# A change to a kernel

A Trainium2 kernel in Tile for eight cores. Each change is traced through the code before it is run; then its result is given, and at the end why.

## The inputs

From the reference program:

~~~python
kernel_name = 'mk_seq_postln_d1_jaxref_r8_66d5f3'
~~~

The reference program's inputs, by name, type and shape, before any split over the cores:

~~~text
L0_attn_x: bfloat16 [2, 2048, 128]
L0_attn_ln_gamma: bfloat16 [128]
L0_attn_ln_beta: bfloat16 [128]
L0_attn_in_proj_w: bfloat16 [512, 128]
L0_attn_conv_w: bfloat16 [256, 1, 4]
L0_attn_conv_b: bfloat16 [256]
L0_attn_x_proj_w: bfloat16 [96, 256]
L0_attn_dt_proj_w: bfloat16 [256, 64]
L0_attn_dt_proj_b: bfloat16 [256]
L0_attn_A_log: bfloat16 [256, 16]
L0_attn_D: bfloat16 [256]
L0_attn_out_proj_w: bfloat16 [128, 256]
L0_ffn_Wg: bfloat16 [128, 8]
L0_ffn_bg: bfloat16 [8]
L0_ffn_W1: bfloat16 [8, 128, 512]
L0_ffn_b1: bfloat16 [8, 512]
L0_ffn_W2: bfloat16 [8, 512, 128]
L0_ffn_b2: bfloat16 [8, 128]
~~~

## The kernel

This version passes the check below.

~~~python
import numpy as np
import ml_dtypes
import concourse.bass as bass
import concourse.tile as tile
from concourse import mybir
F32 = mybir.dt.float32
BF = mybir.dt.bfloat16
HF = mybir.dt.float16
ACTF = mybir.ActivationFunctionType
ALU = mybir.AluOpType
ALL8 = [list(range(8))]
def input_shard_spec():
    return {"L0_attn_x": ("core_a", None, None)}
def _tables():
    un = np.zeros((128, 4, 2, 128))
    red = np.zeros((128, 4, 2, 128))
    for b in range(2):
        for c in range(4):
            for h in range(2):
                for a in range(16):
                    for nh in range(2):
                        src = b * 64 + c * 16 + a
                        dst = nh * 64 + b * 32 + h * 16 + a
                        un[src, c, h, dst] = 1
                        red[dst, c, h, src] = 1
    first = np.zeros((128, 512))
    first[:, 0:128] = np.eye(128)
    first[:, 128:256] = 2 * np.eye(128)
    first[:, 256:320] = np.vstack([np.eye(64), np.eye(64)])
    first[:, 384:512] = np.eye(128, k=-1)
    first[0, 384:511] -= 1
    bf = ml_dtypes.bfloat16
    return first.astype(bf), un.reshape(128, 1024).astype(bf), red.reshape(128, 1024).astype(bf)
def kernel(tc, ins, outs):
    nc = tc.nc
    I = {k.replace("L0_attn_", "").replace("L0_ffn_", "f_"): v for k, v in ins.items()}
    I = {k: v[tuple(slice(None) for _ in v.shape)] for k, v in I.items()}
    out = outs[0][:, :, :]
    first_np, un_np, red_np = _tables()
    t_first = nc.inline_tensor(first_np, name="t_first")
    t_un = nc.inline_tensor(un_np, name="t_un")
    t_red = nc.inline_tensor(red_np, name="t_red")
    t_mask = nc.inline_tensor(np.array([[0.0], [1.0], [1.0], [1.0]], np.float32), name="t_mask")
    pid = nc.sync.partition_id()
    c = pid % 4
    from contextlib import ExitStack
    with ExitStack() as st:
        W = st.enter_context(tc.tile_pool(name="w", bufs=1))
        S = st.enter_context(tc.tile_pool(name="s", bufs=1))
        R = st.enter_context(tc.tile_pool(name="r", bufs=2))
        D = st.enter_context(tc.tile_pool(name="dr", bufs=1, space=bass.MemoryType.DRAM))
        PA = st.enter_context(tc.tile_pool(name="pa", bufs=2, space=bass.MemoryType.PSUM))
        PB = st.enter_context(tc.tile_pool(name="pb", bufs=2, space=bass.MemoryType.PSUM))
        PC = st.enter_context(tc.tile_pool(name="pc", bufs=1, space=bass.MemoryType.PSUM))
        PD = st.enter_context(tc.tile_pool(name="pd", bufs=2, space=bass.MemoryType.PSUM))
        PE_ = st.enter_context(tc.tile_pool(name="pe", bufs=1, space=bass.MemoryType.PSUM))
        xt = S.tile([128, 4, 128], BF, name="xt")
        xh = S.tile([12, 128], BF, name="xh")
        tab = W.tile([128, 512], BF, name="tab")
        w1p = W.tile([128, 8, 512], HF, name="w1p")
        pre = W.tile([128, 2], F32, name="pre")
        eps6 = W.tile([128, 1], F32, name="eps6")
        identb, id2, redA, shift = tab[:, 0:128], tab[:, 128:256], tab[:, 256:384], tab[:, 384:512]
        win = W.tile([128, 2, 2, 128], BF, name="win")
        cw = W.tile([128, 2, 4], BF, name="cw")
        vec = W.tile([128, 8], BF, name="vec")
        xpw = W.tile([96, 256], BF, name="xpw")
        dtw = W.tile([128, 2, 64], BF, name="dtw")
        opw = W.tile([128, 256], BF, name="opw")
        alog = W.tile([128, 8], BF, name="alog")
        unw = W.tile([128, 8, 128], BF, name="unw")
        redw = W.tile([128, 8, 128], BF, name="redw")
        maskt = W.tile([128, 1], F32, name="maskt")
        w1 = W.tile([128, 8, 512], BF, name="w1")
        w2 = W.tile([128, 8, 4, 128], BF, name="w2")
        b2 = W.tile([128, 8, 128], BF, name="b2")
        wg = W.tile([128, 8], BF, name="wg")
        wgf = W.tile([128, 8], F32, name="wgf")
        warm = W.tile([128, 512], BF, name="warm")
        identh = W.tile([128, 128], HF, name="identh")
        identf = W.tile([128, 128], F32, name="identf")
        xperm = W.tile([96, 96], BF, name="xperm")
        vecf = W.tile([128, 8], F32, name="vecf")
        ones_b = W.tile([128, 128], BF, name="ones_b")
        nhalf = W.tile([128, 8], F32, name="nhalf")
        dg = W.tile([128, 8, 128], BF, name="dg")
        wz = W.tile([128, 2, 128], HF, name="wz")
        xpt = W.tile([128, 2, 96], BF, name="xpt")
        dtt = W.tile([64, 2, 128], BF, name="dtt")
        owt = W.tile([128, 2, 128], BF, name="owt")
        A = W.tile([128, 8], F32, name="A")
        st6 = S.tile([128, 5, 6], F32, name="st6")
        mv = S.tile([128, 5, 2], F32, name="mv")
        rstd = S.tile([128, 5], F32, name="rstd")
        hT = S.tile([128, 4, 131], HF, name="hT")
        uc = S.tile([128, 2, 4, 128], HF, name="uc")
        sz = S.tile([128, 2, 4, 128], BF, name="sz")
        xd = S.tile([96, 512], HF, name="xd")
        dd = S.tile([128, 4, 2, 2, 128], BF, name="dd")
        uD = S.tile([128, 2, 4, 128], BF, name="uD")
        NA = 3
        ab = [S.tile([128, 8, 514], F32, name=f"ab{i}") for i in range(NA)]
        dbb = [S.tile([128, 8, 514], BF, name=f"dbb{i}") for i in range(2)]
        hsb = [S.tile([128, 8, 514], BF, name=f"hsb{i}") for i in range(2)]
        bcb = [S.tile([128, 2, 8, 512], HF, name=f"bcb{i}") for i in range(2)]
        zt = ab[2][:, 0:2, 2:514]
        xn = bcb[1][:, 0, 0:2, :].rearrange("p j t -> p (j t)")[:, 0:640].rearrange("p (k t) -> p k t", k=5)
        wconv = bcb[1][:, 1, 0:2, :].rearrange("p h (k d) -> p h k d", k=4)
        rc = [S.tile([128, 2, 2, 128], BF, name=f"rc{k}") for k in range(4)]
        bcd = [D.tile([32, 8, 128], HF, name=f"bcd{k}") for k in range(4)]
        yr = [S.tile([128, 256], BF, name=f"yr{k}") for k in range(4)]
        ev = [D.tile([8, 128, 128], BF, name=f"ev{k}") for k in range(4)]
        x1e = S.tile([128, 4, 129], F32, name="x1e")
        x1 = x1e[:, :, 0:128]
        x1T = S.tile([128, 4, 128], HF, name="x1T")
        acc = S.tile([128, 4, 128], F32, name="acc")
        wgt = S.tile([128, 4, 8], F32, name="wgt")
        fo = S.tile([128, 4, 128], BF, name="fo")
        shared = [t[:] for t in rc + bcd + yr + ev]
        EN = mybir.EngineType
        with tc.collective(replica_groups=ALL8, shared_outs=shared, sems=16) as cc, tc.manual_schedule(
            engines={EN.Pool, EN.DVE, EN.Activation, EN.PE, EN.SP}
        ):
            sm = cc.sems
            x = I["x"]
            ap = bass.AP
            nc.scalar.dma_start(out=cw[:], in_=I["conv_w"].rearrange("(h p) o k -> p h (o k)", p=128))
            nc.scalar.dma_start(out=tab[:], in_=t_first[:, :])
            nc.scalar.dma_start(out=win[:].rearrange("p q h m -> p (q h) m"), in_=I["in_proj_w"].rearrange("(g p) m -> p g m", p=128))
            v0 = x[0, bass.ds(c * 128, 128), :]
            nc.sync.dma_start(
                out=xt[:], in_=ap(v0.tensor, v0.offset, [[128, 128], [512 * 128, 4], [1, 128]], runtime_checks=v0.runtime_checks)
            )
            vh = x[0, bass.ds(c * 128 + 509, 3), :]
            nc.sync.dma_start(
                out=xh[3:12, :], in_=ap(vh.tensor, vh.offset, [[512 * 128, 3], [128, 3], [1, 128]], runtime_checks=vh.runtime_checks)
            )
            nc.sync.dma_start(out=xh[0:3, :], in_=x[0, bass.ds((c * 128 + 2045) % 2048, 3), :])
            nc.scalar.dma_start(out=xpw[:], in_=I["x_proj_w"][:, :])
            nc.scalar.dma_start(out=dtw[:], in_=I["dt_proj_w"].rearrange("(h p) m -> p h m", p=128))
            for i, nm in enumerate(["ln_gamma", "ln_beta"]):
                nc.gpsimd.dma_start(out=vec[:, i : i + 1], in_=I[nm].unsqueeze(1))
            for i, nm in enumerate(["conv_b", "dt_proj_b", "D"]):
                nc.gpsimd.dma_start(out=vec[:, 2 + 2 * i : 4 + 2 * i], in_=I[nm].rearrange("(h p) -> p h", p=128))
            nc.sync.dma_start(out=maskt[:], in_=t_mask[bass.ds(c, 1), :].to_broadcast([128, 1]))
            w2v = I["f_W2"].rearrange("e (q h) d -> h e q d", h=128)
            nc.sync.dma_start(out=unw[:].rearrange("p a b -> p (a b)"), in_=t_un[:, :])
            nc.sync.dma_start(out=w1[:], in_=I["f_W1"].rearrange("e d h -> d e h"))
            nc.sync.dma_start(out=w2[:, 0:4], in_=w2v[:, 0:4])
            for nh in range(2):
                for b in range(2):
                    va = I["A_log"][bass.ds(pid * 16, 16), nh * 8 : nh * 8 + 8]
                    nc.sync.dma_start(
                        out=alog[nh * 64 + b * 32 : nh * 64 + b * 32 + 32, :],
                        in_=ap(va.tensor, va.offset, [[128 * 16, 2], [16, 16], [1, 8]], runtime_checks=va.runtime_checks),
                    )
            nc.scalar.dma_start(out=opw[:], in_=I["out_proj_w"][:, :])
            nc.vector.memset(warm[:], 0.0)
            scr = [PD.tile([128, 512], F32, name="pd")[:]]
            def keep(n):
                for _ in range(n):
                    nc.tensor.matmul(scr[0], warm[:, 0:128], warm[:, 0 : scr[0].shape[-1]], start=scr[0].shape[-1] == 512, stop=scr[0].shape[-1] == 512, skip_group_check=True)
            keep(10)
            nc.gpsimd.memset(nhalf[:], -0.5)
            nc.gpsimd.memset(eps6[:], 1e-6)
            nc.scalar.activation(pre[:, 0:1], warm[:, 0:1], ACTF.Sqrt)
            nc.gpsimd.tensor_copy(vecf[:], vec[:])
            for t in ab:
                nc.gpsimd.memset(t[:, :, 0:2], 0.0)
            for t in dbb:
                nc.gpsimd.memset(t[:, :, 0:2], 0.0)
            nc.gpsimd.memset(ones_b[:], 1.0)
            nc.gpsimd.memset(x1e[:, :, 128:129], 1.0)
            nc.gpsimd.memset(b2[:], 0.0)
            nc.gpsimd.dma_start(out=w1p[127:128], in_=I["f_b1"].unsqueeze(0))
            nc.gpsimd.dma_start(out=wgf[127:128], in_=I["f_bg"].unsqueeze(0))
            nc.vector.tensor_copy(identh[:], identb)
            nc.vector.tensor_copy(identf[:], identb)
            nc.vector.tensor_copy(xperm[:, 0:64], identb[0:96, 0:64])
            nc.vector.tensor_copy(
                xperm[:, 64:96].rearrange("p (n q j) -> p n q j", n=2, q=2),
                identb[0:96, 64:96].rearrange("p (q n j) -> p n q j", n=2, q=2),
            )
            nc.vector.memset(mv[:, 4, :], 1.0)
            nc.vector.tensor_tensor(
                out=dg[:],
                in0=identb.unsqueeze(1).to_broadcast([128, 8, 128]),
                in1=cw[:].rearrange("p h k -> p (h k)").unsqueeze(2).to_broadcast([128, 8, 128]),
                op=ALU.mult,
            )
            for h in range(2):
                ps = PA.tile([128, 4, 128], F32, name="ps")
                nc.tensor.matmul(ps[:], win[:, 0, h, :], dg[:, 4 * h : 4 * h + 4, :], start=True, stop=True)
                if h == 0:
                    nc.scalar.copy(wconv[:, h], ps[:])
            pw_ = PC.tile([128, 4, 128], F32, name="py")
            for h in range(2):
                nc.tensor.matmul(pw_[:, h, :], win[:, 1, h, :], identb, start=True, stop=True)
            for k in range(4):
                nc.vector.bn_stats(st6[:, k, :], xt[:, k, :])
            nc.vector.bn_stats(st6[0:12, 4, :], xh[:])
            for k in range(4):
                nc.vector.bn_aggr(mv[:, k, :], st6[:, k, :])
            nc.vector.bn_aggr(mv[0:12, 4, :], st6[0:12, 4, :])
            nc.scalar.activation(rstd[:], mv[:, :, 1], ACTF.Sqrt, bias=eps6[:, 0:1])
            nc.scalar.copy(wconv[:, 1], ps[:])
            nc.vector.tensor_copy(wz[:], pw_[:, 0:2, :])
            nc.vector.reciprocal(rstd[:], rstd[:])
            pe1 = PE_.tile([128, 4, 128], F32, name="pe")
            for h in range(2):
                nc.tensor.matmul(pe1[:, h, 0:96], xpw[:, h * 128 : h * 128 + 128], xperm[0:96, 0:96], start=True, stop=True)
                nc.tensor.matmul(pe1[0:64, 2 + h, :], dtw[:, h, :], identb, start=True, stop=True)
            for h in range(2):
                nc.tensor.matmul(pw_[:, 2 + h, :], opw[:, h * 128 : h * 128 + 128], identb, start=True, stop=True)
            nc.scalar.copy(xpt[:], pe1[:, 0:2, 0:96])
            nc.scalar.copy(dtt[:], pe1[0:64, 2:4, :])
            nc.scalar.activation(pre[:, 1:2], warm[:, 0:1], ACTF.Silu)
            keep(4)
            for k in range(4):
                nc.vector.tensor_scalar(xn[:, k, :], xt[:, k, :], mv[:, k, 0:1], rstd[:, k : k + 1], ALU.subtract, ALU.mult)
            nc.vector.tensor_scalar(xn[0:12, 4, :], xh[:], mv[0:12, 4, 0:1], rstd[0:12, 4:5], ALU.subtract, ALU.mult)
            nc.vector.tensor_scalar_mul(owt[:], pw_[:, 2:4, :], 0.5)
            ps = PD.tile([128, 4, 128], F32, name="pd")
            for k in range(4):
                nc.tensor.matmul(ps[:, k, :], xn[:, k, :], identh[:], start=True, stop=True)
            ps2 = PE_.tile([128, 512], F32, name="pe")
            nc.tensor.matmul(ps2[:, 0:12], xn[0:12, 4, :], identh[0:12, 0:12], start=True, stop=True)
            keep(4)
            nc.vector.tensor_scalar(hT[:, 0:2, 3:131], ps[:, 0:2], vecf[:, 0:1], vecf[:, 1:2], ALU.mult, ALU.add)
            nc.scalar.activation(hT[:, 2:4, 3:131], ps[:, 2:4], ACTF.Identity, bias=vecf[:, 1:2], scale=vecf[:, 0:1])
            nc.vector.tensor_scalar(
                hT[:, :, 0:3], ps2[:, 0:12].rearrange("p (k t) -> p k t", k=4), vecf[:, 0:1], vecf[:, 1:2], ALU.mult, ALU.add
            )
            nc.vector.tensor_scalar_mul(hT[:, 0, 0:3], hT[:, 0, 0:3], maskt[:, 0:1])
            pz = [PC.tile([128, 512], F32, name="py"), PE_.tile([128, 512], F32, name="pe")]
            px = PD.tile([128, 512], F32, name="pd")
            n0 = n1 = 0
            def send_bc(k):
                return cc.remote_dma_broadcast_einops(
                    bcd[k][:], xd[64:96, k * 128 : k * 128 + 128], remote_sem=sm[k], repeat="R n t -> S n R t"
                )
            def send_rc(k):
                return cc.remote_dma_broadcast_einops(
                    rc[k][:].rearrange("p a b d -> p (a b d)"),
                    dd[:, k].rearrange("p a b d -> p (a b d)"),
                    remote_sem=sm[4 + k],
                    rearrange="R (S a) f -> S (R a) f",
                    sizes={"a": 16},
                )
            for h in range(2):
                nc.tensor.matmul(pz[h][:], wz[:, h, :], hT[:, :, 3:131], start=True, stop=True)
                nc.scalar.activation(zt[:, h], pz[h][:], ACTF.Tanh, scale=0.5)
                nc.vector.scalar_tensor_tensor(
                    sz[:, h].rearrange("p k t -> p (k t)"), zt[:, h], 1.0, pz[h][:], ALU.add, ALU.mult
                )
            pcv = [PA.tile([128, 4, 128], F32, name="ps") for _ in range(2)]
            for i in range(2):
                for h in range(2):
                    for kk in range(4):
                        nc.tensor.matmul(
                            pcv[i][:, 2 * h : 2 * h + 2],
                            wconv[:, h, kk, :],
                            hT[:, 2 * i : 2 * i + 2, kk : kk + 128],
                            start=(kk == 0),
                            stop=(kk == 3),
                        )
            for i in range(2):
                for h in range(2):
                    nc.scalar.activation(uc[:, h, 2 * i : 2 * i + 2], pcv[i][:, 2 * h : 2 * h + 2], ACTF.Silu, bias=vecf[:, 2 + h : 3 + h])
                for h in range(2):
                    nc.tensor.matmul(px[0:96, i * 256 : i * 256 + 256], xpt[:, h, :], uc[:, h, 2 * i : 2 * i + 2], start=(h == 0), stop=(h == 1))
                if i == 0:
                    nc.vector.tensor_copy(xd[64:96, 0:128], px[64:96, 0:128])
                    n0 = send_bc(0)
                nc.vector.tensor_copy(xd[0:64, i * 256 : i * 256 + 256], px[0:64, i * 256 : i * 256 + 256])
            nc.vector.tensor_copy(xd[64:96, 128:512], px[64:96, 128:512])
            for i in range(2):
                ps = PA.tile([128, 4, 128], F32, name="ps")
                for h in range(2):
                    nc.tensor.matmul(ps[:, 2 * h : 2 * h + 2], dtt[:, h, :], xd[0:64, i * 256 : i * 256 + 256], start=True, stop=True)
                for h in range(2):
                    nc.scalar.activation(dd[:, 2 * i : 2 * i + 2, 0, h, :], ps[:, 2 * h : 2 * h + 2], ACTF.Softplus, bias=vecf[:, 4 + h : 5 + h])
                nc.vector.tensor_tensor(
                    out=dd[:, 2 * i : 2 * i + 2, 1, :, :],
                    in0=dd[:, 2 * i : 2 * i + 2, 0, :, :],
                    in1=uc[:, :, 2 * i : 2 * i + 2, :].rearrange("p h k t -> p k h t"),
                    op=ALU.mult,
                )
                for k in (2 * i, 2 * i + 1):
                    n1 = send_rc(k)
                if i == 0:
                    for k in range(1, 4):
                        send_bc(k)
            for k in range(4):
                cc.wait_inc(sm[k], n0, acquire=[bcd[k][:]])
                cc.wait_inc(sm[4 + k], n1, acquire=[rc[k][:]])
            for h in range(2):
                nc.vector.tensor_scalar_mul(uD[:, h], uc[:, h], vecf[:, 6 + h : 7 + h])
            nc.vector.tensor_tensor(out=uD[:], in0=uD[:], in1=sz[:], op=ALU.mult)
            scr[0] = PD.tile([128, 512], F32, name="pd")[:]
            keep(7)
            nc.scalar.activation(A[:], alog[:], ACTF.Exp)
            nc.vector.tensor_scalar_mul(A[:], A[:], -1.0)
            def load_moe():
                nc.sync.dma_start(out=b2[0:1], in_=I["f_b2"].unsqueeze(0))
                nc.sync.dma_start(out=wg[:], in_=I["f_Wg"][:, :])
            def shift_w1(e):
                p = PA.tile([128, 512], F32, name="ps")
                nc.tensor.matmul(p[:], shift, w1[:, e, :], start=True, stop=True)
                nc.scalar.copy(w1p[0:127, e, :], p[0:127])
            def load_bc(k, q, lo=0, hi=8):
                bc = bcb[k % 2]
                for nh in range(2):
                    for b in range(2):
                        p0 = nh * 64 + b * 32
                        src = bcd[k][q * 8 + nh * 16 + lo : q * 8 + nh * 16 + hi, 4 * b : 4 * b + 4, :]
                        src = src.rearrange("n c t -> n (c t)").unsqueeze(0).to_broadcast([32, hi - lo, 512])
                        nc.sync.dma_start(out=bc[p0 : p0 + 32, q, lo:hi], in_=src)
            pdl = {}
            dut = {}
            pdu = {}
            def unperm_u(k):
                pdu[k] = PA.tile([128, 512], F32, name="ps")
                unperm_(k, 1, pdu[k])
                dut[k] = R.tile([128, 512], BF, name="du", bufs=4)
                nc.scalar.copy(dut[k][:], pdu[k][:])
            def unperm_d(k):
                pdl[k] = PB.tile([128, 512], F32, name="pb")
                unperm_(k, 0, pdl[k])
            def unperm_(k, q, pp):
                for c4 in range(4):
                    for h in range(2):
                        nc.tensor.matmul(
                            pp[:, c4 * 128 : c4 * 128 + 128], unw[:, c4 * 2 + h, :], rc[k][:, q, h, :], start=(h == 0), stop=(h == 1)
                        )
            def exp_(n):
                k, j = divmod(n, 8)
                nc.scalar.activation(ab[k % NA][:, j, 2:514], pdl[k][:], ACTF.Exp, scale=A[:, j : j + 1])
            def db(p, eng):
                k, q = divmod(p, 4)
                eng.tensor_tensor(
                    out=dbb[k % 2][:, 2 * q : 2 * q + 2, 2:514],
                    in0=dut[k][:].unsqueeze(1).to_broadcast([128, 2, 512]),
                    in1=bcb[k % 2][:, 0, 2 * q : 2 * q + 2],
                    op=ALU.mult,
                )
            def db1(j):
                nc.vector.tensor_tensor(out=dbb[0][:, j, 2:514], in0=dut[0][:], in1=bcb[0][:, 0, j], op=ALU.mult)
            def col(p):
                k, q = divmod(p, 4)
                if k:
                    f = nc.vector.tensor_copy if k == 1 else nc.scalar.copy
                    f(dbb[k % 2][:, 2 * q : 2 * q + 2, 1:2], hsb[(k - 1) % 2][:, 2 * q : 2 * q + 2, 513:514])
            def scan(n):
                k, j = divmod(n, 8)
                nc.vector.tensor_tensor_scan(hsb[k % 2][:, j], ab[k % NA][:, j], dbb[k % 2][:, j], 0.0, ALU.mult, ALU.add)
            def hc2(n):
                k, j = divmod(n, 8)
                nc.vector.tensor_tensor(
                    out=dbb[k % 2][:, j : j + 2, 2:514], in0=hsb[k % 2][:, j : j + 2, 2:514], in1=bcb[k % 2][:, 1, j : j + 2], op=ALU.mult
                )
            def hcs(ms):
                ms = list(ms)
                while ms:
                    if len(ms) > 1 and ms[1] == ms[0] + 1:
                        hc2(ms[0])
                        ms = ms[2:]
                    else:
                        hc(ms.pop(0), nc.vector)
            def hc(n, eng):
                k, j = divmod(n, 8)
                eng.tensor_tensor(out=dbb[k % 2][:, j, 2:514], in0=hsb[k % 2][:, j, 2:514], in1=bcb[k % 2][:, 1, j], op=ALU.mult)
            py = {}
            cnt = {}
            def red(n):
                k, j = divmod(n, 8)
                i = cnt.get(k, 0)
                cnt[k] = i + 1
                if n >= 29:
                    for h in range(2):
                        for c4 in range(4):
                            nc.tensor.matmul(
                                py[k][:, h * 128 : h * 128 + 128],
                                redw[:, c4 * 2 + h, :],
                                dbb[k % 2][:, j, 2 + c4 * 128 : 2 + c4 * 128 + 128],
                                start=False,
                                stop=(n == 31 and c4 == 3 and h == 1),
                                skip_group_check=True,
                            )
                    if n == 31:
                        ycopy(k, py[k])
                    return
                last = 7 if k < 3 else 4
                if i == 0:
                    py[k] = PC.tile([128, 512], F32, name="py")
                p = py[k]
                nc.tensor.matmul(p[:], redA, dbb[k % 2][:, j, 2:514], start=(i == 0), stop=(i == last))
                if i == last:
                    ya = R.tile([128, 512], BF, name="ya")
                    nc.scalar.copy(ya[:], p[:])
                    py[k] = ya
            def ycopy(k, p):
                ys = R.tile([128, 256], BF, name="ys")
                nc.scalar.copy(ys[:], p[:, 0:256])
                py[k] = ys
            def red2(k):
                p = PA.tile([128, 512], F32, name="ps") if k < 3 else PC.tile([128, 512], F32, name="py")
                for h in range(2):
                    for c4 in range(4):
                        nc.tensor.matmul(
                            p[:, h * 128 : h * 128 + 128],
                            redw[:, c4 * 2 + h, :],
                            py[k][:, c4 * 128 : c4 * 128 + 128],
                            start=(c4 == 0 and h == 0),
                            stop=(k < 3 and c4 == 3 and h == 1),
                            skip_group_check=True,
                        )
                if k == 3:
                    py[k] = p
                    return
                ycopy(k, p)
            def ysend(k):
                n = cc.remote_dma_broadcast_einops(yr[k][:], py[k][:], remote_sem=sm[8 + k], rearrange="R (S a) f -> S (R a) f", sizes={"a": 16})
                cc.wait_inc(sm[8 + k], n, acquire=[yr[k][:]])
            s3 = {}
            ygs = {}
            def s3a(k):
                yg = R.tile([128, 2, 128], BF, name="yg")
                nc.vector.tensor_tensor(out=yg[:], in0=yr[k][:].rearrange("p (h t) -> p h t", h=2), in1=sz[:, :, k, :], op=ALU.mult)
                ygs[k] = yg
            def s3a_pre(k):
                po = PE_.tile([128, 512], F32, name="pe")
                po = po[:, 0:128]
                nc.tensor.matmul(po, id2, xt[:, k, :], start=True, stop=False)
                for h in range(2):
                    nc.tensor.matmul(po, uD[:, h, k, :], owt[:, h, :], start=False, stop=False)
                s3[k] = po
            def s3a_pe(k):
                po, yg = s3[k], ygs[k]
                for h in range(2):
                    nc.tensor.matmul(po, yg[:, h, :], owt[:, h, :], start=False, stop=(h == 1))
                s3[k] = po
            def ln_stats(src):
                s6 = R.tile([128, 6], F32, name="s6")
                m2 = R.tile([128, 2], F32, name="m2")
                nc.vector.bn_stats(s6[:], src)
                nc.vector.bn_aggr(m2[:], s6[:])
                rs = R.tile([128, 1], F32, name="rs")
                nc.vector.tensor_scalar_add(rs[:], m2[:, 1:2], 1e-5)
                nc.gpsimd.tensor_tensor(out=rs[:], in0=rs[:], in1=nhalf[:, 0:1], op=ALU.pow)
                return m2, rs
            def s3b(k):
                s3[k] = (s3[k],) + ln_stats(s3[k])
            def s3c(k):
                po, m2, rs = s3[k]
                nc.vector.tensor_scalar(x1[:, k, :], po, m2[:, 0:1], rs[:, 0:1], ALU.subtract, ALU.mult)
            def s3c_pe(k):
                pt = PE_.tile([128, 512], F32, name="pe")[:, 0:128]
                nc.tensor.transpose(pt, x1e[:, k, 1:129], identf[:])
                x1Tf = R.tile([128, 128], F32, name="x1Tf")
                nc.scalar.copy(x1T[:, k, :], pt)
                nc.scalar.copy(x1Tf[:], pt)
                s3[k] = x1Tf
            def s3c_lg(k):
                x1Tf = s3[k]
                pg = PE_.tile([128, 512], F32, name="pe")
                nc.tensor.matmul(pg[:, 0:8], x1Tf[:], wgf[:], start=True, stop=True)
                s3[k] = pg
            def s3d(k):
                pg = s3[k]
                m8 = R.tile([128, 8], F32, name="m8")
                nc.vector.max(m8[:], pg[:, 0:8])
                nm = R.tile([128, 1], F32, name="nm")
                nc.vector.tensor_scalar_mul(nm[:], m8[:, 0:1], -0.5)
                s3[k] = (pg, m8, nm)
            def s3d_a(k):
                pg, m8, nm = s3[k]
                th = R.tile([128, 8], F32, name="th")
                nc.scalar.activation(th[:], pg[:, 0:8], ACTF.Tanh, bias=nm[:, 0:1], scale=0.5)
                lg = R.tile([128, 8], F32, name="lg")
                nc.scalar.copy(lg[:], pg[:, 0:8])
                pg = lg
                s3[k] = (pg, m8, th)
            def s3e(k):
                pg, m8, th = s3[k]
                dn = R.tile([128, 8], F32, name="dn")
                V = nc.vector
                ops = [
                    lambda: V.tensor_scalar(dn[:], th[:], -1.0, 1.0, ALU.mult, ALU.add),
                    lambda: V.reciprocal(dn[:], dn[:]),
                    lambda: V.scalar_tensor_tensor(ex[:], th[:], 1.0, dn[:], ALU.add, ALU.mult, accum_out=su[:]),
                    lambda: V.reciprocal(su[:], su[:]),
                    lambda: V.scalar_tensor_tensor(ex[:], pg[:, 0:8], m8[:, 1:2], ex[:], ALU.is_ge, ALU.mult),
                    lambda: V.tensor_scalar_mul(wgt[:, k, :], ex[:], su[:, 0:1]),
                ]
                ex = R.tile([128, 8], F32, name="ex")
                su = R.tile([128, 1], F32, name="su")
                drips.extend(ops)
            drips = []
            def drip():
                if drips:
                    drips.pop(0)()
            gts = {}
            pos = {}
            def moe1(k, e):
                moe1_pe(k, e)
                gelu(k, e)
            phs = {}
            def moe1_pe(k, e):
                ph = PA.tile([128, 4, 128], F32, name="ps")
                for q in range(4):
                    nc.tensor.matmul(ph[:, q, :], w1p[:, e, q * 128 : q * 128 + 128], x1T[:, k, :], start=True, stop=True)
                phs[k, e] = ph
            def gelu(k, e):
                ph = phs.pop((k, e))
                g = R.tile([128, 4, 128], BF, name="g", bufs=6)
                nc.scalar.activation(g[:], ph[:], ACTF.Gelu)
                gts[k, e] = g
            banks = []
            accp = []
            scaled = {}
            used = [0]
            owner = {}
            def moe2(k, e):
                if not banks:
                    banks.extend([PD.tile([128, 512], F32, name="pd"), PD.tile([128, 512], F32, name="pd"), PB.tile([128, 512], F32, name="pb")])
                i = used[0] % len(banks)
                if owner.get(i) in pos:
                    moe_dve(*owner[i])
                owner[i] = (k, e)
                po = banks[i][:, 0:128]
                used[0] += 1
                nc.tensor.matmul(po, ones_b[:], b2[:, e, :], start=True, stop=False)
                for q in range(4):
                    nc.tensor.matmul(po, gts[k, e][:, q, :], w2[:, e, q, :], start=False, stop=(q == 3))
                pos[k, e] = po
            def moe_pe(k, e):
                if e < 8:
                    moe1(k, e)
                if e >= 1:
                    moe2(k, e - 1)
            def moe_dve(k, e):
                if (k, e) not in pos:
                    return
                if on_act(k, e):
                    sc = R.tile([128, 128], HF, name="sc", bufs=4)
                    nc.scalar.activation(sc[:], pos.pop((k, e)), ACTF.Identity, scale=wgt[:, k, e : e + 1])
                    scaled[k, e] = sc
                    return
                src = x1[:, k, :] if e == 0 or (k, e) == (1, 4) else acc[:, k, :]
                nc.vector.scalar_tensor_tensor(
                    acc[:, k, :], pos.pop((k, e)), wgt[:, k, e : e + 1], src, ALU.mult, ALU.add
                )
            def on_act(k, e):
                return k == 0 or (k == 1 and e < 4)
            def moe_acc(k, e):
                o = accp[0][:, k * 128 : k * 128 + 128]
                nc.tensor.matmul(o, identh[:], scaled[k, e][:], start=(e == 0), stop=(k == 1 and e == 3), skip_group_check=True)
                if k == 0 and e == 7:
                    nc.tensor.matmul(o, identf[:], x1[:, k, :], start=False, stop=True, skip_group_check=True)
            def facc(k):
                return accp[0][:, k * 128 : k * 128 + 128] if k < 1 else acc[:, k, :]
            def fin_a(k):
                V = nc.vector
                s6 = R.tile([128, 6], F32, name="s6")
                m2 = R.tile([128, 2], F32, name="m2")
                rs = R.tile([128, 1], F32, name="rs")
                def last():
                    V.tensor_scalar_add(rs[:], m2[:, 1:2], 1e-5)
                    nc.gpsimd.tensor_tensor(out=rs[:], in0=rs[:], in1=nhalf[:, 0:1], op=ALU.pow)
                ops = [lambda: V.bn_stats(s6[:], facc(k)), lambda: V.bn_aggr(m2[:], s6[:]), last]
                if k == 1:
                    ops.insert(0, lambda: V.tensor_tensor(out=acc[:, 1, :], in0=acc[:, 1, :], in1=accp[0][:, 128:256], op=ALU.add))
                fins.extend(ops)
                s3[k] = (m2, rs)
            fins = []
            ov = out.rearrange("b (k c p) d -> k b c (p d)", k=4, c=4, p=128)
            def fin_b(k):
                m2, rs = s3[k]
                nc.vector.tensor_scalar(fo[:, k, :], facc(k), m2[:, 0:1], rs[:, 0:1], ALU.subtract, ALU.mult)
            def fin_c(k):
                n = cc.remote_dma_broadcast_einops(ev[k][:], fo[:, k, :], remote_sem=sm[12 + k], repeat="R p f -> S R p f")
                cc.wait_inc(sm[12 + k], n, acquire=[ev[k][:]])
                nc.sync.dma_start(out=ov[k], in_=ev[k][:].rearrange("(b c) p f -> b c (p f)", b=2))
            load_bc(0, 0, 0, 2)
            load_bc(0, 0, 2, 4)
            load_bc(0, 0, 4, 8)
            load_bc(0, 1, 0, 4)
            load_bc(0, 1, 4, 8)
            load_bc(1, 0)
            nc.sync.dma_start(out=redw[:].rearrange("p a b -> p (a b)"), in_=t_red[:, :])
            load_bc(1, 1)
            unperm_u(0)
            unperm_d(0)
            db1(0)
            for n in range(8):
                exp_(n)
                if n == 3:
                    unperm_u(1)
                    unperm_d(1)
            for n in range(8, 16):
                exp_(n)
                if n == 9:
                    unperm_u(2)
                    unperm_d(2)
            for n in range(16, 24):
                exp_(n)
                if n == 17:
                    unperm_u(3)
            load_moe()
            for p in range(1, 4):
                db(p, nc.gpsimd)
            slots = {}
            pslots = {}
            mslots = {}
            def put(n, f, *a):
                slots.setdefault(n, []).append((f, a))
            def putp(n, f, *a):
                pslots.setdefault(n, []).append((f, a))
            for k in range(3):
                putp((12, 20, 27)[k], s3a_pre, k)
            for k, tt in ((0, (13, 14, 15, 17, 18, 18, 19, 19, 20)), (1, (20, 21, 22, 23, 24, 24, 25, 25, 26)), (2, (28, 29, 30, 99, 99, 99, 99, 99, 99))):
                for f, p_, n in zip((s3a, s3a_pe, s3b, s3c, s3c_pe, s3c_lg, s3d, s3d_a, s3e), (0, 1, 0, 0, 1, 1, 0, 1, 0), tt):
                    (putp if p_ else put)(n, f, k)
            seq = [(k, e) for k in range(4) for e in range(8)]
            mcount = {19: 1, 20: 1, 21: 1, 22: 2, 23: 1, 24: 2, 25: 1, 26: 2, 27: 2, 28: 1}
            aslots = {}
            cslots = {}
            i = 0
            for n in sorted(mcount):
                for _ in range(mcount[n]):
                    mslots.setdefault(n, []).append(i)
                    if i >= 2 and on_act(*seq[i - 2]):
                        at = max(n + 1, 23 + 5 * seq[i - 2][0])
                        aslots.setdefault(at, []).append(seq[i - 2])
                        cslots.setdefault(at + 1, []).append(seq[i - 2])
                    i += 1
            def moe_pos(i):
                if i < 32:
                    moe1(*seq[i])
                if i >= 2:
                    moe2(*seq[i - 2])
            on_pool = {1, 8, 16, 20, 24, 25, 26, 27, 28, 30}
            pool_q = []
            dve_q = []
            red_q = []
            for n in range(32):
                k, j = divmod(n, 8)
                for m in [m for m in pool_q if m <= n - 1]:
                    hc(m, nc.gpsimd)
                    pool_q.remove(m)
                if n % 2 == 0 and 4 <= n // 2 + 3 < 16:
                    db(n // 2 + 3, nc.gpsimd)
                if n == 10:
                    unperm_d(3)
                if n % 2 and 4 <= (n + 1) // 2 < 8:
                    col((n + 1) // 2)
                scan(n)
                if n % 2 and 8 <= (n + 5) // 2 < 16:
                    col((n + 5) // 2)
                if n == 0:
                    db1(1)
                    load_bc(2, 0)
                for fs in ((s3d, s3d_a), (s3e,)):
                    for f, a_ in slots.get(n, []) + pslots.get(n, []):
                        if f in fs:
                            f(*a_)
                drip()
                if n == 30:
                    hc(30, nc.gpsimd)
                else:
                    (pool_q if n in on_pool else dve_q).append(n)
                red_q.append(n)
                if j == 7:
                    hcs(dve_q)
                    dve_q = []
                for m in [m for m in red_q if m not in dve_q and m <= n - 3 - (m in on_pool) * (3 if n < 24 else 1) or (n == 30 and m < 29) or (n == 31 and m < 30)]:
                    if m == 29:
                        red2(3)
                    red(m)
                    red_q.remove(m)
                if 10 <= n < 18:
                    exp_(n + 14)
                    shift_w1(n - 10)
                if n == 16:
                    pw = PA.tile([128, 512], F32, name="ps")
                    nc.tensor.matmul(pw[:, 0:8], shift, wg[:], start=True, stop=True)
                    nc.scalar.copy(wgf[0:127], pw[0:127, 0:8])
                if n < 15:
                    keep(2)
                elif n == 15:
                    accp.append(PB.tile([128, 512], F32, name="pb"))
                    nc.tensor.matmul(accp[0][:], warm[:, 0:128], warm[:], start=True, stop=True, skip_group_check=True)
                    scr[0] = accp[0][:, 256:512]
                for f, a_ in pslots.get(n, ()):
                    if f in (s3a_pre, s3a_pe, s3c_pe):
                        f(*a_)
                for k_, e in cslots.get(n, ()):
                    moe_acc(k_, e)
                for k_, e in aslots.get(n, ()):
                    moe_dve(k_, e)
                lgs = [a_ for f, a_ in pslots.get(n, ()) if f is s3c_lg]
                for i in mslots.get(n, ()):
                    moe_pos(i)
                    if lgs:
                        s3c_lg(*lgs.pop())
                for a_ in lgs:
                    s3c_lg(*a_)
                if j == 0 and k >= 1:
                    for m in [m for m in red_q if m < n]:
                        red(m)
                        red_q.remove(m)
                if j == 1 and k >= 1:
                    red2(k - 1)
                for f, a_ in pslots.get(n, ()):
                    if f not in (s3d_a, s3a_pre, s3a_pe, s3c_pe, s3c_lg):
                        f(*a_)
                for f, a_ in slots.get(n, ()):
                    if f not in (s3d, s3e):
                        f(*a_)
                if 15 <= n < 26:
                    keep(2)
                drip()
                lag = 2 if n < 6 else 1
                ms = [m for m in dve_q if m <= n - lag]
                if ms and (len(ms) > 1 or ms[0] + 1 in on_pool or ms[0] <= n - 3 or n >= 29):
                    hcs(ms)
                    dve_q = [m for m in dve_q if m not in ms]
                drip()
                if j == 2 and k >= 1:
                    ysend(k - 1)
                if n == 10:
                    load_bc(2, 1)
                    load_bc(3, 0)
                if n in (13, 15):
                    e = n - 9
                    nc.sync.dma_start(out=w2[:, e : e + 2], in_=w2v[:, e : e + 2])
                if j == 7 and k == 1:
                    load_bc(3, 1)
            s3c(2)
            for m in red_q:
                red(m)
            ysend(3)
            s3c_pe(2)
            fin_a(0)
            while fins:
                fins.pop(0)()
            banks.append(PC.tile([128, 512], F32, name="py"))
            for q in (32, 33):
                for k, e in cslots.get(q, ()):
                    moe_acc(k, e)
                for k, e in aslots.get(q, ()):
                    moe_dve(k, e)
            def m1(i):
                if i < 32:
                    moe1(*seq[i])
            def m2_(i):
                moe2(*seq[i - 2])
            def ms(i):
                if not on_act(*seq[i - 2]):
                    moe_dve(*seq[i - 2])
            def pos_(i):
                m1(i)
                m2_(i)
                ms(i)
            def mix(a_):
                n = min(len(fins), len(drips))
                while drips or fins:
                    if drips:
                        drips.pop(0)()
                    if fins:
                        fins.pop(0)()
            def m1p(i):
                moe1_pe(*seq[i])
            def m1g(i):
                gelu(*seq[i])
            def dr(a_):
                q = drips or fins
                if q:
                    q.pop(0)()
            tail = [
                (m1, 14), (m2_, 14), (s3c_lg, 2), (ms, 14), (m1, 15), (s3d, 2), (m2_, 15), (s3d_a, 2), (ms, 15),
                (m1, 16), (s3a, 3), (s3e, 2), (dr, 0), (m2_, 16), (s3a_pre, 3), (dr, 0), (dr, 0),
                (m1, 17), (s3a_pe, 3), (ms, 16), (dr, 0), (dr, 0), (s3b, 3), (dr, 0), (m2_, 17), (ms, 17),
                (m1, 18), (m2_, 18), (s3c, 3), (ms, 18), (fin_b, 0), (fin_c, 0), (fin_a, 1), (dr, 0),
                (m1, 19), (m2_, 19), (ms, 19), (dr, 0),
                (m1, 20), (s3c_pe, 3), (m2_, 20), (ms, 20), (dr, 0),
                (m1p, 21), (s3c_lg, 3), (m1g, 21), (m2_, 21), (s3d, 3), (dr, 0), (ms, 21),
                (s3d_a, 3), (m1, 22), (m2_, 22), (s3e, 3), (dr, 0), (ms, 22), (dr, 0), (fin_b, 1), (fin_c, 1), (dr, 0),
                (m1, 23), (m2_, 23), (ms, 23), (dr, 0), (m1, 24), (m2_, 24), (dr, 0), (ms, 24), (dr, 0),
                (pos_, 25), (fin_a, 2), (dr, 0), (pos_, 26), (dr, 0),
                (pos_, 27), (dr, 0),
                (pos_, 28), (pos_, 29), (fin_b, 2), (fin_c, 2),
                (pos_, 30), (pos_, 31), (pos_, 32), (pos_, 33),
                (fin_a, 3), (mix, 0), (fin_b, 3), (fin_c, 3),
            ]
            for f, a_ in tail:
                f(a_)
~~~

## The check

Each version is built for the chip and then run in the instruction-level simulator with its race detector on. The run must end, and the outputs must be finite and agree with the reference within bounds. A version can fail by a data race, a semaphore race, a deadlock, NaN or inf, wrong values, a read of memory that it has not written, or a refusal by the build. The simulator fills memory that was never written with NaN and refuses most reads of bytes that still belong to an earlier tile. Tile gives a tile its slot at its first write; tiles of one tag take their slots in the order in which the code first writes them, while other ready work may be reordered; a deadlock over slots is found when the kernel is built.

## Change 1, to the kernel above

~~~diff
--- before.py
+++ after.py
@@ -73,7 +73,7 @@
         maskt = W.tile([128, 1], F32, name="maskt")
         w1 = W.tile([128, 8, 512], BF, name="w1")
         w2 = W.tile([128, 8, 4, 128], BF, name="w2")
-        b2 = W.tile([128, 8, 128], BF, name="b2")
+        b2 = W.tile([8, 128], BF, name="b2")
         wg = W.tile([128, 8], BF, name="wg")
         wgf = W.tile([128, 8], F32, name="wgf")
         warm = W.tile([128, 512], BF, name="warm")
@@ -81,7 +81,6 @@
         identf = W.tile([128, 128], F32, name="identf")
         xperm = W.tile([96, 96], BF, name="xperm")
         vecf = W.tile([128, 8], F32, name="vecf")
-        ones_b = W.tile([128, 128], BF, name="ones_b")
         nhalf = W.tile([128, 8], F32, name="nhalf")
         dg = W.tile([128, 8, 128], BF, name="dg")
         wz = W.tile([128, 2, 128], HF, name="wz")
@@ -115,6 +114,8 @@
         x1T = S.tile([128, 4, 128], HF, name="x1T")
         acc = S.tile([128, 4, 128], F32, name="acc")
         wgt = S.tile([128, 4, 8], F32, name="wgt")
+        wgh = S.tile([128, 4, 8], HF, name="wgh")
+        wTh = S.tile([8, 4, 128], HF, name="wTh")
         fo = S.tile([128, 4, 128], BF, name="fo")
         shared = [t[:] for t in rc + bcd + yr + ev]
         EN = mybir.EngineType
@@ -169,9 +170,7 @@
                 nc.gpsimd.memset(t[:, :, 0:2], 0.0)
             for t in dbb:
                 nc.gpsimd.memset(t[:, :, 0:2], 0.0)
-            nc.gpsimd.memset(ones_b[:], 1.0)
             nc.gpsimd.memset(x1e[:, :, 128:129], 1.0)
-            nc.gpsimd.memset(b2[:], 0.0)
             nc.gpsimd.dma_start(out=w1p[127:128], in_=I["f_b1"].unsqueeze(0))
             nc.gpsimd.dma_start(out=wgf[127:128], in_=I["f_bg"].unsqueeze(0))
             nc.vector.tensor_copy(identh[:], identb)
@@ -302,7 +301,7 @@
             nc.scalar.activation(A[:], alog[:], ACTF.Exp)
             nc.vector.tensor_scalar_mul(A[:], A[:], -1.0)
             def load_moe():
-                nc.sync.dma_start(out=b2[0:1], in_=I["f_b2"].unsqueeze(0))
+                nc.sync.dma_start(out=b2[:], in_=I["f_b2"][:, :])
                 nc.sync.dma_start(out=wg[:], in_=I["f_Wg"][:, :])
             def shift_w1(e):
                 p = PA.tile([128, 512], F32, name="ps")
@@ -492,6 +491,7 @@
                     lambda: V.reciprocal(su[:], su[:]),
                     lambda: V.scalar_tensor_tensor(ex[:], pg[:, 0:8], m8[:, 1:2], ex[:], ALU.is_ge, ALU.mult),
                     lambda: V.tensor_scalar_mul(wgt[:, k, :], ex[:], su[:, 0:1]),
+                    lambda: nc.gpsimd.tensor_copy(wgh[:, k, :], wgt[:, k, :]),
                 ]
                 ex = R.tile([128, 8], F32, name="ex")
                 su = R.tile([128, 1], F32, name="su")
@@ -530,9 +530,8 @@
                 owner[i] = (k, e)
                 po = banks[i][:, 0:128]
                 used[0] += 1
-                nc.tensor.matmul(po, ones_b[:], b2[:, e, :], start=True, stop=False)
                 for q in range(4):
-                    nc.tensor.matmul(po, gts[k, e][:, q, :], w2[:, e, q, :], start=False, stop=(q == 3))
+                    nc.tensor.matmul(po, gts[k, e][:, q, :], w2[:, e, q, :], start=(q == 0), stop=(q == 3))
                 pos[k, e] = po
             def moe_pe(k, e):
                 if e < 8:
@@ -558,6 +557,20 @@
                 nc.tensor.matmul(o, identh[:], scaled[k, e][:], start=(e == 0), stop=(k == 1 and e == 3), skip_group_check=True)
                 if k == 0 and e == 7:
                     nc.tensor.matmul(o, identf[:], x1[:, k, :], start=False, stop=True, skip_group_check=True)
+            pb2 = {}
+            def bias_t(k):
+                pt = PE_.tile([128, 512], F32, name="pe")
+                nc.tensor.matmul(pt[0:8, 0:128], wgh[:, k, :], identh[:], start=True, stop=True)
+                (nc.scalar.copy if k < 2 else nc.vector.tensor_copy)(wTh[:, k, :], pt[0:8, 0:128])
+                pb2[k] = pt
+            def bias_mm(k):
+                if k < 2:
+                    o = accp[0][:, k * 128 : k * 128 + 128]
+                    nc.tensor.matmul(o, wTh[:, k, :], b2[:], start=False, stop=False, skip_group_check=True)
+                else:
+                    nc.tensor.matmul(pb2[k][:, 128:256], wTh[:, k, :], b2[:], start=True, stop=True)
+            def bias_add(k):
+                nc.vector.tensor_tensor(out=acc[:, k, :], in0=acc[:, k, :], in1=pb2[k][:, 128:256], op=ALU.add)
             def facc(k):
                 return accp[0][:, k * 128 : k * 128 + 128] if k < 1 else acc[:, k, :]
             def fin_a(k):
@@ -697,8 +710,12 @@
                         f(*a_)
                 for k_, e in cslots.get(n, ()):
                     moe_acc(k_, e)
+                    if e == 0:
+                        bias_mm(k_)
                 for k_, e in aslots.get(n, ()):
                     moe_dve(k_, e)
+                if n in (22, 27):
+                    bias_t(n // 27)
                 lgs = [a_ for f, a_ in pslots.get(n, ()) if f is s3c_lg]
                 for i in mslots.get(n, ()):
                     moe_pos(i)
@@ -782,15 +799,15 @@
                 (m1, 14), (m2_, 14), (s3c_lg, 2), (ms, 14), (m1, 15), (s3d, 2), (m2_, 15), (s3d_a, 2), (ms, 15),
                 (m1, 16), (s3a, 3), (s3e, 2), (dr, 0), (m2_, 16), (s3a_pre, 3), (dr, 0), (dr, 0),
                 (m1, 17), (s3a_pe, 3), (ms, 16), (dr, 0), (dr, 0), (s3b, 3), (dr, 0), (m2_, 17), (ms, 17),
-                (m1, 18), (m2_, 18), (s3c, 3), (ms, 18), (fin_b, 0), (fin_c, 0), (fin_a, 1), (dr, 0),
+                (m1, 18), (bias_t, 2), (m2_, 18), (bias_mm, 2), (s3c, 3), (ms, 18), (fin_b, 0), (fin_c, 0), (fin_a, 1), (dr, 0),
                 (m1, 19), (m2_, 19), (ms, 19), (dr, 0),
                 (m1, 20), (s3c_pe, 3), (m2_, 20), (ms, 20), (dr, 0),
                 (m1p, 21), (s3c_lg, 3), (m1g, 21), (m2_, 21), (s3d, 3), (dr, 0), (ms, 21),
                 (s3d_a, 3), (m1, 22), (m2_, 22), (s3e, 3), (dr, 0), (ms, 22), (dr, 0), (fin_b, 1), (fin_c, 1), (dr, 0),
                 (m1, 23), (m2_, 23), (ms, 23), (dr, 0), (m1, 24), (m2_, 24), (dr, 0), (ms, 24), (dr, 0),
-                (pos_, 25), (fin_a, 2), (dr, 0), (pos_, 26), (dr, 0),
+                (pos_, 25),(bias_add, 2), (fin_a, 2), (dr, 0), (pos_, 26), (dr, 0),
                 (pos_, 27), (dr, 0),
-                (pos_, 28), (pos_, 29), (fin_b, 2), (fin_c, 2),
+                (pos_, 28), (bias_t, 3), (pos_, 29), (bias_mm, 3), (bias_add, 3), (fin_b, 2), (fin_c, 2),
                 (pos_, 30), (pos_, 31), (pos_, 32), (pos_, 33),
                 (fin_a, 3), (mix, 0), (fin_b, 3), (fin_c, 3),
             ]
~~~

### Trace

1. The hunks, in order.
 - `b2` goes from `[128, 8, 128]` to `[8, 128]` BF.
 - `ones_b` and its memset go, and so does the `b2` memset.
 - New SBUF tiles are `wgh [128,4,8]` HF and `wTh [8,4,128]` HF.
 - `load_moe` fills all of `b2` from `f_b2`.
 - `s3e` gets a seventh op, a Pool copy of `wgt[:, k]` to `wgh[:, k]`.
 - `moe2` drops the bias matmul, and `start=(q == 0)` moves to the first expert matmul.
 - New helpers are `bias_t` (allocates tag "pe" in `PE_`, bufs=1), `bias_mm` and `bias_add`.
 - In the loop, `bias_mm(k_)` follows `moe_acc` at e == 0, and `bias_t` runs at n = 22 and n = 27.
 - The tail gets `bias_t`, `bias_mm` and `bias_add` for k = 2 and 3.

2. `b2`: is every byte written before it is read? `nc.sync.dma_start(out=b2[:], in_=I["f_b2"][:, :])` covers the 8 x 128 tile, and it is issued in `load_moe` before the main loop. The only readers are the `bias_mm` calls. The old users of `ones_b` and the `b2` memset go with the removed matmul. This closes.

3. `moe2`: does each accumulation still begin with a clear? For q = 0, `start` is True; for q = 1 and 2 it is False; q = 3 stops. Output columns 0:128 of one bank are the only group there, so the group begins cleanly. Closed.

4. Operands of the new matmuls. `wgh[:, k, :]` is [128, 8] and `identh` [128, 128], so the result is [8, 128], which is `pt[0:8, 0:128]`. `wTh[:, k, :]` is [8, 128] and `b2` [8, 128], so the result is [128, 128]. The HF/BF pairing has a model in `dtt` (BF) against `xd` (HF). The Pool copy touches SBUF only; the copies out of PSUM are on ACT or DVE. The shapes and engines are legal.

5. `accp` for k < 2: does `bias_mm` clear or lose a sum? It uses `start=False`, and comes right after `moe_acc(k, 0)`, which has `start=True`. For k = 0 the `aslots` entry is 23, so `cslots` is 24; for k = 1 they are 28 and 29. In the Trainium skill's PSUM page, a start in a bank clears bits over the whole bank, not data. The start of (1, 0) therefore comes only after the k = 0 additions are issued, as in the code before the change, and the k = 1 bias adds after its own start has set the bits of its columns. This closes.

6. When is `wgh[:, 0]` ready? `s3e(0)` is at n = 20 and queues seven ops. Three `drip()` calls an iteration give ops 1-3 at n = 20, ops 4-6 at n = 21, and op 7 at the first drip of n = 22. `bias_t(0)` stands after that drip. Written first, so it closes.

7. The same for `wgh[:, 1]`. `s3e(1)` is at n = 26: ops 1-3 run there. At n = 27 the first drip runs op 4, the second reciprocal; then `if n in (22, 27): bias_t(n // 27)` issues `bias_t(1)`. Ops 5 and 6 run later in n = 27, and op 7 at n = 28. The matmul thus reads `wgh[:, 1, :]` in code order before its writer. This is an unwritten read, if the build gets that far.

8. The slot of tag "pe", which has one buffer. At n = 22, who holds it? `s3a_pre(1)` at n = 20 made `po(1)`; its last PE writer is `s3a_pe(1)` at n = 21, and its readers are `s3b(1)` at n = 22 and `s3c(1)` at n = 23, both DVE and both issued after `bias_t(0)`. The new matmul must wait for `s3c(1)`. Does DVE need PE or ACT work behind that wait before it reaches `s3c(1)`? Scans 22 and 23 use exponentials issued by n = 17 (`exp_(n + 14)` at n = 8 and 9 would be below the range; 22 and 23 come from the loop before). Their dbb columns come from earlier `col` calls and Pool. `s3b(1)`'s power is on Pool. No line leads back to the blocked PE or ACT entries, so here it is only a stall.

9. Correction to step 8: exponentials 16 to 23 are all issued by `for n in range(16, 24): exp_(n)` before the main loop, so the conclusion stands.

10. The slot at n = 27. The `pslots` pass runs `s3a_pre(2)` first (`putp((12, 20, 27)[k], s3a_pre, k)`), with `start=True`, and this takes the one "pe" slot for `po(2)`. Then `bias_t(1)` runs in the same iteration and its first write needs that slot. What must finish to free `po(2)`? `s3a_pe(2)` at n = 29, a PE matmul into `po`; `s3b(2)` at n = 30; and `s3c(2)` after the loop. The kernel's `manual_schedule` names `EN.PE`, so PE work keeps its written order: `bias_t(1)` at n = 27 precedes `s3a_pe(2)` at n = 29. `bias_t(1)` waits for the release of `po(2)`, and that release waits for a PE instruction behind `bias_t(1)`. That is a cycle on one queue.

11. Could a second buffer break it? `PE_` has bufs=1 and every tile there is named "pe". PA 2, PB 2, PC 1, PD 2 and PE 1 are eight banks, all in use, and the diff changes no bufs. Nothing breaks the cycle.

12. The tail. `(s3a_pre, 3)` and `(s3a_pe, 3)` come before `(bias_t, 2)`, and `(s3c, 3)` comes after it. `bias_t(2)`'s matmul waits for `s3c(3)` on DVE to release `po(3)`, while its `nc.vector.tensor_copy` from `pt` sits on DVE ahead of `s3c(3)` and waits for that matmul. This is a second cycle, between PE and DVE. `pb2[2]` is also held until `bias_add(2)` after `pos_ 25`, while `s3c_pe(3)` and `s3c_lg(3)` ask for "pe" before that and feed `s3d(3)` on DVE; that adds a third.

13. Weighing. The unwritten `wgh[:, 1]` is a real fault, but it shows only when instructions execute. The slot cycles at n = 27 and in the tail follow from the written order and are met while the kernel is built, so they come first. The forecast is a deadlock over the single "pe" slot, with the early `wgh` read as the fault behind it.

Verdict before the run: it deadlocks (chance of passing: 3 in 100).

### Result

The version deadlocked.

~~~text
concourse.bass_interp.DeadlockException: Deadlock detected!
Tile pe_1006 (needed by I-1007, InstMatmult from kernel.py::563) is waiting for a slot of tag 'pe' (without tag= or offset=, a tile's tag is its name) of pool 'pe' (bufs=1); all of that tag's slots are held by pe_999.
If the tiles on a line above must be live at the same time, raise bufs= for their tag or give some of them another tag.
Core 0, ins I-1008, InstTensorCopy from kernel.py::564 deadlocked waiting for instruction I-1007, InstMatmult from kernel.py::563 to complete in instruction I-1008
Core 0, ins I-1010, InstMatmult from kernel.py::512 deadlocked waiting for instruction I-1007, InstMatmult from kernel.py::563 to start in instruction I-1010
Core 0, ins I-1011, InstMatmult from kernel.py::512 deadlocked waiting for instruction I-1010, InstMatmult from kernel.py::512 to start in instruction I-1011
Core 0, ins I-1012, InstMatmult from kernel.py::512 deadlocked waiting for instruction I-1011, InstMatmult from kernel.py::512 to start in instruction I-1012
Core 0, ins I-1015, InstActivation from kernel.py::517 deadlocked waiting for instruction I-1011, InstMatmult from kernel.py::512 to complete in instruction I-1015
Core 0, ins I-1015, InstActivation from kernel.py::517 deadlocked waiting for instruction I-1013, InstMatmult from /
~~~

## Trying a fix

Step 10 found this cycle. Counting names from `s3a_pre(2)` at n = 27, pe_999 is `po(2)`, pe_1006 is the `pt` of `bias_t(1)`, and I-1007 is its matmul. Steps 7 and 12 give the early `wgh[:, 1]` read and the tail cycles, mended here too.

~~~diff
--- before.py
+++ after.py
@@ -632,5 +632,5 @@
                 pslots.setdefault(n, []).append((f, a))
             for k in range(3):
-                putp((12, 20, 27)[k], s3a_pre, k)
+                putp((12, 20, 29)[k], s3a_pre, k)
             for k, tt in ((0, (13, 14, 15, 17, 18, 18, 19, 19, 20)), (1, (20, 21, 22, 23, 24, 24, 25, 25, 26)), (2, (28, 29, 30, 99, 99, 99, 99, 99, 99))):
                 for f, p_, n in zip((s3a, s3a_pe, s3b, s3c, s3c_pe, s3c_lg, s3d, s3d_a, s3e), (0, 1, 0, 0, 1, 1, 0, 1, 0), tt):
@@ -715,6 +715,6 @@
                 for k_, e in aslots.get(n, ()):
                     moe_dve(k_, e)
-                if n in (22, 27):
-                    bias_t(n // 27)
+                if n in (22, 28):
+                    bias_t(n // 28)
                 lgs = [a_ for f, a_ in pslots.get(n, ()) if f is s3c_lg]
                 for i in mslots.get(n, ()):
@@ -800,11 +800,11 @@
                 (m1, 16), (s3a, 3), (s3e, 2), (dr, 0), (m2_, 16), (s3a_pre, 3), (dr, 0), (dr, 0),
                 (m1, 17), (s3a_pe, 3), (ms, 16), (dr, 0), (dr, 0), (s3b, 3), (dr, 0), (m2_, 17), (ms, 17),
-                (m1, 18), (bias_t, 2), (m2_, 18), (bias_mm, 2), (s3c, 3), (ms, 18), (fin_b, 0), (fin_c, 0), (fin_a, 1), (dr, 0),
-                (m1, 19), (m2_, 19), (ms, 19), (dr, 0),
+                (m1, 18), (m2_, 18), (s3c, 3), (ms, 18), (dr, 0), (fin_b, 0), (fin_c, 0), (fin_a, 1), (dr, 0),
+                (m1, 19), (bias_t, 2), (m2_, 19), (bias_mm, 2), (ms, 19), (bias_add, 2), (dr, 0),
                 (m1, 20), (s3c_pe, 3), (m2_, 20), (ms, 20), (dr, 0),
                 (m1p, 21), (s3c_lg, 3), (m1g, 21), (m2_, 21), (s3d, 3), (dr, 0), (ms, 21),
                 (s3d_a, 3), (m1, 22), (m2_, 22), (s3e, 3), (dr, 0), (ms, 22), (dr, 0), (fin_b, 1), (fin_c, 1), (dr, 0),
                 (m1, 23), (m2_, 23), (ms, 23), (dr, 0), (m1, 24), (m2_, 24), (dr, 0), (ms, 24), (dr, 0),
-                (pos_, 25),(bias_add, 2), (fin_a, 2), (dr, 0), (pos_, 26), (dr, 0),
+                (pos_, 25), (fin_a, 2), (dr, 0), (dr, 0), (pos_, 26), (dr, 0),
                 (pos_, 27), (dr, 0),
                 (pos_, 28), (bias_t, 3), (pos_, 29), (bias_mm, 3), (bias_add, 3), (fin_b, 2), (fin_c, 2),
~~~

At n = 28 `bias_t(1)` follows the seventh drip and finds "pe" free; `s3a_pre(2)` at 29 still precedes `s3a_pe(2)`. In the tail the k = 2 bias lies wholly between `s3c(3)` and `s3c_pe(3)`. Two extra `(dr, 0)` pay for the seventh `s3e` ops: without them `wgh[:, 2]` comes late and `fin_b(1)` and `fin_b(2)` outrun their `rs`. The remaining risk is an uncounted wait at n = 22 or a numeric bound. Chance of passing: 88 in 100.

The patched version passed the check.

The run confirms that the patched version passes as a whole, though not on a chip; no hunk was tested alone. The patch cures the cycles and keeps the whole change, but `s3a_pre(2)` comes two iterations later, and `s3c_pe(3)` waits for `bias_add(2)`. Calling `bias_t(1)` above the `pslots` pass at n = 28 would let `s3a_pre(2)` come at 28 instead of 29; this is untried. "`wgh[:, 2]` comes late" is false: the moved `bias_t(2)` already follows the `dr` after `fin_a(1)`.

## Why change 1 failed

The slot rule in the message decides the case: a new tile of a one-buffer tag waits until the holder's last use, and `manual_schedule` lists `EN.PE`, so no later PE use of the holder can overtake that wait. Before the change no other "pe" tile was requested between `s3a_pre(2)` and `s3c(2)`, nor between `s3a_pre(3)` and `s3c(3)`.

On a chip. The build stops while the instructions are being ordered, so no program exists and nothing reaches a chip.

The trace in hindsight. Step 10 decided it, and its numbers (27, 29, 30, after the loop) recount. The block came at n = 27, so the request at n = 22 was only a stall.

Step 7's early read of `wgh[:, 1, :]` is real on the page but was never run; the patched version moves the call to n = 28, after the copy.

Step 12 missed two further slips, neither of them run. Only six `dr` entries stand between `s3e(2)` and `bias_t(2)`, so the seventh op, the copy to `wgh[:, 2]`, comes after its reader. The longer queue also leaves `fin_b(1)` ahead of the last op of `fin_a(1)`, and `fin_b(2)` ahead of the last two ops of `fin_a(2)`. In the patched version the later place of `bias_t(2)` removes the first, and the two added `dr` entries remove the second.

To carry over. When a change requests a tile of a tag whose slots are all held, under a fixed engine order, list the remaining uses of the holders. If the release of every slot waits, directly or through other work, for an instruction that is ordered behind the wait of the new request, the build deadlocks; otherwise the request is only a stall. When an op joins a queue that is drained by counted calls, recount every later consumer.
